# Attention readout stage: some transposed context chunks arrive by DMA, laid out on the host, instead of through TensorE, with the semaphore counts adapted

A Trainium2 kernel in raw Bass, reviewed for correctness before it was run.

## The reference

~~~python
import numpy as np
import jax
import jax.numpy as jnp
def _softmax(x, axis=-1):
    return jax.nn.softmax(x, axis=axis)
def _gelu(x):
    return jax.nn.gelu(x, approximate=True)
def _silu(x):
    return jax.nn.silu(x)
def _sigmoid(x):
    return jax.nn.sigmoid(x)
def _layernorm(x, axis=-1, eps=1e-05):
    m = jnp.mean(x, axis=axis, keepdims=True)
    v = jnp.var(x, axis=axis, keepdims=True)
    return (x - m) / jnp.sqrt(v + eps)
def _scatter_add(tgt, idx, src, axis=0):
    return tgt.at[idx].add(src)
def _segment_sum(src, seg, n):
    return jax.ops.segment_sum(src, seg, n)
kernel_name = 'mk_perceiver_d1_seqx_r2_f409d2'
def setup_inputs(seed: int=0):
    np.random.seed(seed)
    _w = jnp.asarray
    def _rec_inputs():
        import jax
        import jax.numpy as jnp
        _rk = jax.random.key(seed)
        x = -0.000125 + 0.9999 * jax.random.normal(jax.random.fold_in(_rk, 1), (32, 32, 1024), jnp.float32)
        _lenS = 32 - jax.random.randint(jax.random.fold_in(_rk, 7), (32,), 0, max(1, 32 // 4) + 1, jnp.int32)
        _lenS2 = 257 - jax.random.randint(jax.random.fold_in(_rk, 8), (32,), 0, max(1, 257 // 4) + 1, jnp.int32)
        _ctx_2048P = jax.random.normal(jax.random.fold_in(_rk, 11), (32, 16, 1024), jnp.float32)
        _ctx_2048c = jax.random.dirichlet(jax.random.fold_in(_rk, 511), 0.3 * jnp.ones((16,), jnp.float32), (32, 257))
        _ctx_2048t = jnp.einsum('bsk,bkd->bsd', _ctx_2048c, _ctx_2048P)
        _ctx_2048t = _ctx_2048t * jax.lax.rsqrt(jnp.mean(jnp.square(_ctx_2048t)) + 1e-12) * 0.953939
        ctx_2048 = -0.000514642 + 1.00011 * (_ctx_2048t + 0.3 * jax.random.normal(jax.random.fold_in(_rk, 611), (32, 257, 1024), jnp.float32))
        _validS = jnp.arange(32)[None, :] < _lenS[:, None]
        _validS2 = jnp.arange(257)[None, :] < _lenS2[:, None]
        _causal = jnp.tril(jnp.ones((32, 32), dtype=bool))
        mask_BxS2_bk0 = jnp.logical_not(jnp.broadcast_to(_validS2[:, :], (32, 257)))
        return (x, ctx_2048, mask_BxS2_bk0)
    x, ctx_2048, mask_BxS2_bk0 = _rec_inputs()
    def _L0_xattn_setup():
        import jax, jax.numpy as jnp
        import numpy as np
        key = jax.random.key(seed)
        k1, k2, k3 = jax.random.split(key, 3)
        B, S, D, M = (8, 1024, 1024, 128)
        hidden_states = jax.random.normal(k1, (B, S, D), dtype=jnp.float32)
        memory_tokens = jax.random.normal(k2, (B, M, D), dtype=jnp.float32)
        memory_mask = jax.random.randint(k3, (B, M), 0, 2).astype(jnp.bool_)
        return {'hidden_states': hidden_states, 'memory_tokens': memory_tokens, 'memory_mask': memory_mask}
    _L0_xattn_all = _L0_xattn_setup()
    _L0_xattn_in = {k: v for k, v in _L0_xattn_all.items() if k in ()}
    del _L0_xattn_all
    def _L0_attn_setup():
        import jax, jax.numpy as jnp
        import numpy as np
        D_MODEL = 1024
        NUM_HEADS = 16
        DK = D_MODEL // NUM_HEADS
        key = jax.random.key(seed)
        kx, kq, kk, kv, ko = jax.random.split(key, 5)
        s = 1.0 / np.sqrt(D_MODEL)
        return {'x': jax.random.normal(kx, (4, 1024, D_MODEL), dtype=jnp.float32), 'Wq': jax.random.normal(kq, (D_MODEL, D_MODEL), dtype=jnp.float32) * s, 'Wk': jax.random.normal(kk, (D_MODEL, D_MODEL), dtype=jnp.float32) * s, 'Wv': jax.random.normal(kv, (D_MODEL, D_MODEL), dtype=jnp.float32) * s, 'Wo': jax.random.normal(ko, (D_MODEL, D_MODEL), dtype=jnp.float32) * s}
    _L0_attn_all = _L0_attn_setup()
    _L0_attn_in = {k: v for k, v in _L0_attn_all.items() if k in ('Wq', 'Wk', 'Wv', 'Wo')}
    del _L0_attn_all
    def _L0_ffn_setup():
        import jax, jax.numpy as jnp
        import numpy as np
        DIM_IN = 1024
        DIM_HIDDEN = 4096
        key = jax.random.key(seed)
        k_x, k_g, k_u, k_d = jax.random.split(key, 4)
        s_in = 1.0 / np.sqrt(DIM_IN)
        s_hid = 1.0 / np.sqrt(DIM_HIDDEN)
        x = jax.random.normal(k_x, (4, 1024, DIM_IN), dtype=jnp.float32)
        w_gate = jax.random.uniform(k_g, (DIM_HIDDEN, DIM_IN), jnp.float32, -s_in, s_in)
        w_up = jax.random.uniform(k_u, (DIM_HIDDEN, DIM_IN), jnp.float32, -s_in, s_in)
        w_down = jax.random.uniform(k_d, (DIM_IN, DIM_HIDDEN), jnp.float32, -s_hid, s_hid)
        return {'x': x, 'w_gate': w_gate, 'w_up': w_up, 'w_down': w_down}
    _L0_ffn_all = _L0_ffn_setup()
    _L0_ffn_in = {k: v for k, v in _L0_ffn_all.items() if k in ('w_gate', 'w_up', 'w_down')}
    del _L0_ffn_all
    return {'x': x, 'ctx_2048': ctx_2048, 'mask_BxS2_bk0': mask_BxS2_bk0, 'L0_attn_Wq': _L0_attn_in['Wq'], 'L0_attn_Wk': _L0_attn_in['Wk'], 'L0_attn_Wv': _L0_attn_in['Wv'], 'L0_attn_Wo': _L0_attn_in['Wo'], 'L0_ffn_w_gate': _L0_ffn_in['w_gate'], 'L0_ffn_w_up': _L0_ffn_in['w_up'], 'L0_ffn_w_down': _L0_ffn_in['w_down']}
def reference(x, ctx_2048, mask_BxS2_bk0, L0_attn_Wq, L0_attn_Wk, L0_attn_Wv, L0_attn_Wo, L0_ffn_w_gate, L0_ffn_w_up, L0_ffn_w_down):
    import jax
    import jax.numpy as jnp
    def _L0_xattn_ref(hidden_states, memory_tokens, memory_mask):
        import jax, jax.numpy as jnp
        import numpy as np
        B, S, D = hidden_states.shape
        scale = 1.0 / jnp.sqrt(jnp.asarray(D, hidden_states.dtype))
        scores = jnp.einsum('bsd,bmd->bsm', hidden_states, memory_tokens) * scale
        neg_inf = jnp.asarray(-1e+30, scores.dtype)
        scores = jnp.where(memory_mask[:, None, :], scores, neg_inf)
        attn = jax.nn.softmax(scores, axis=-1)
        readout = jnp.einsum('bsm,bmd->bsd', attn, memory_tokens)
        valid_b = jnp.any(memory_mask, axis=-1)
        out = jnp.where(valid_b[:, None, None], readout, jnp.zeros_like(readout))
        return out
    def _L0_attn_ref(x, Wq, Wk, Wv, Wo):
        import jax, jax.numpy as jnp
        import numpy as np
        D_MODEL = 1024
        NUM_HEADS = 16
        DK = D_MODEL // NUM_HEADS
        B, S, D = x.shape
        H, dk = (NUM_HEADS, DK)
        q = (x @ Wq.T).reshape(B, S, H, dk).transpose(0, 2, 1, 3)
        k = (x @ Wk.T).reshape(B, S, H, dk).transpose(0, 2, 1, 3)
        v = (x @ Wv.T).reshape(B, S, H, dk).transpose(0, 2, 1, 3)
        scores = jnp.einsum('bhqd,bhkd->bhqk', q, k) / jnp.sqrt(jnp.float32(dk))
        causal = jnp.tril(jnp.ones((S, S), dtype=bool))
        scores = jnp.where(causal, scores, jnp.finfo(scores.dtype).min)
        probs = jax.nn.softmax(scores, axis=-1)
        attn = jnp.einsum('bhqk,bhkd->bhqd', probs, v)
        attn = attn.transpose(0, 2, 1, 3).reshape(B, S, D)
        return attn @ Wo.T
    def _L0_ffn_ref(x, w_gate, w_up, w_down):
        import jax, jax.numpy as jnp
        import numpy as np
        DIM_IN = 1024
        DIM_HIDDEN = 4096
        gate = jnp.einsum('bsd,hd->bsh', x, w_gate)
        up = jnp.einsum('bsd,hd->bsh', x, w_up)
        gated = jax.nn.silu(gate) * up
        return jnp.einsum('bsh,dh->bsd', gated, w_down)
    x = x + _L0_xattn_ref(_layernorm(x, axis=-1), ctx_2048, mask_BxS2_bk0)
    x = x + _L0_attn_ref(_layernorm(x, axis=-1), L0_attn_Wq, L0_attn_Wk, L0_attn_Wv, L0_attn_Wo)
    x = x + _L0_ffn_ref(_layernorm(x, axis=-1), L0_ffn_w_gate, L0_ffn_w_up, L0_ffn_w_down)
    return x
_drawn_inputs = setup_inputs
def setup_inputs(seed=0):
    import zlib
    import numpy as np
    out = dict(_drawn_inputs(seed))
    spreads = {}
    factors = {}
    for name, (base, spread) in spreads.items():
        noise = np.random.default_rng([zlib.crc32(name.encode()), seed]).standard_normal(out[name].shape)
        drawn = base * np.exp(spread * noise) if base else spread * noise
        out[name] = jnp.asarray(drawn.astype(out[name].dtype))
    for name, factor in factors.items():
        out[name] = (out[name] * factor).astype(out[name].dtype)
    return out
~~~

## The kernel before

This version passed the check below.

Parts that the change does not touch are left out, as marked.

~~~python
from contextlib import ExitStack
import concourse.bass as bass
from concourse import mybir
ALU = mybir.AluOpType
ACT = mybir.ActivationFunctionType
AX = mybir.AxisListType
F32 = mybir.dt.float32
F32R = mybir.dt.float32r
U8 = mybir.dt.uint8
P = 128
B, S, D, M = 32, 32, 1024, 257
MB = M // P * P
MT = MB // P
NT = B * S // P
BT = P // S
KD = D // P
HALF = 512
UNIT = 2048
H, DK = 16, 64
HG = 4
NG = H // HG
FT = HG * DK // P
DH = 4096
NC = DH // 256
SLOTS = 4
BIG = 1e30
CAUSAL_FILL = -3e38
EPS = 1e-5
RING = 3
KP = KD // 2
SC, PT, RO = 4, 5, 6
ATT_PAIRS = 4 * NG
ATT_USES = ATT_PAIRS // SLOTS
FFN_SLOTS = 3
BLK = 512
RAW_BLOCKS, RAW_SLOTS = 12, 6
WB, HB, BLOCK_SLOTS = 21, 7, 7
PRODUCTS = 14
FIRST_ADDS, ADDS = 2 * NT, 14
def build(nc, x_in, ctx_in, w_in, block_in, mask_in, ext_in, ext_t_in, out):
    stack = ExitStack()
    with stack:
        offsets = {}
        def sb(where, name, shape, dt=F32):
            offsets[name] = nc.sbuf_base
            return where.enter_context(nc.sbuf_tensor(name, shape, dt))
        def sb_at(name, over, at, shape, dt=F32):
            return nc.alloc_sbuf_tensor_at(name, shape, dt, offset=offsets[over] + at)
        def sem(name):
            return stack.enter_context(nc.semaphore(name))
        x = sb(stack, "x", [P, NT, D])
        xn = [sb(stack, f"xn{i}", [P, D]) for i in range(2)]
        ident = sb(stack, "ident", [P, P])
        causal = sb(stack, "causal", [P, S])
        stats = sb(stack, "stats", [P, 2, 6])
# ... lines 56 to 66 left out
        a = ExitStack()
        ctx0 = sb(a, "ctx0", [P, BT, 2, MT, HALF])
        ctx2 = sb(a, "ctx2", [P, BT, 2, MT, HALF])
        cT = [sb(a, f"cT{i}", [P, BT, 2, MB + 2]) for i in range(RING)]
        ctx1 = sb(a, "ctx1", [P, BT, 2, MT, HALF])
        ctx = [ctx0, ctx1, ctx2]
        xt = sb(a, "xt", [P, KD, P])
        pT = sb(a, "pT", [P, MT, P])
# ... lines 75 to 86 left out
        a.close()
        xT_hi = [None, sb(stack, "xT_hi1", [P, KD, HALF], F32R)]
        xT_lo = [None, sb(stack, "xT_lo1", [P, KD, HALF], F32R)]
        xT_hi[0] = sb(stack, "xT_hi0", [P, KD, HALF], F32R)
        xT_lo[0] = sb(stack, "xT_lo0", [P, KD, HALF], F32R)
# ... lines 92 to 120 left out
        KB = 1024
# ... lines 122 to 133 left out
        ps = stack.enter_context(nc.psum_tensor("ps", [P, 8, HALF], F32))
        x_full = [sem(f"x_full{i}") for i in range(4)]
        ctx_full = [[sem(f"ctx_full{i}_{h}") for h in range(2)] for i in range(RING)]
        first_full = [[sem(f"first_full{h}_{b}") for b in range(BT)] for h in range(2)]
        ext_column = sem("ext_column")
        inv_ready = sem("inv_ready")
        ext_weighted = sem("ext_weighted")
        ext_added = sem("ext_added")
        mask_full = sem("mask_full")
        ext_full = [sem(f"ext_full{i}") for i in range(2)]
        ext_t_full = sem("ext_t_full")
        stored = sem("stored")
        raw_full = [sem(f"raw_full{i}") for i in range(SLOTS)]
        split_done = [sem(f"split_done{i}") for i in range(SLOTS)]
        hi_done = sem("hi_done")
        const_done = sem("const_done")
        dve_first = sem("dve_first")
        dve_own = sem("dve_own")
        next_var_ready = sem("next_var_ready")
        next_scale_ready = sem("next_scale_ready")
        next_ready = sem("next_ready")
        next_psum = sem("next_psum")
        next_act_done = sem("next_act_done")
        next_dve_done = sem("next_dve_done")
        c_psum = sem("c_psum")
        c_act_done = sem("c_act_done")
        c_dve_done = sem("c_dve_done")
        scores_done = sem("scores_done")
        scores_read = sem("scores_read")
        top_ready = sem("top_ready")
        exp_done = sem("exp_done")
        pt_psum = sem("pt_psum")
        pt_ready = sem("pt_ready")
        readout_done = sem("readout_done")
        readout_free = sem("readout_free")
        var_ready = sem("var_ready")
        pow_done = sem("pow_done")
        mean_scaled = sem("mean_scaled")
        scale_ready = sem("scale_ready")
        xn_ready = sem("xn_ready")
# ... lines 174 to 212 left out
        c_done = sem("c_done")
        gate_silu = sem("gate_silu")
        hid_summed = sem("hid_summed")
        hid_diff = sem("hid_diff")
        hid_hi = sem("hid_hi")
        hid_lo = sem("hid_lo")
        hid_lo_late = sem("hid_lo_late")
        pair_done = sem("pair_done")
        def sg(half):
            return xn[0][:, half * HALF:(half + 1) * HALF]
        def gf(half):
            return xn[1][:, half * HALF:(half + 1) * HALF]
        block = stack.enter_context(nc.Block())
        def by_act(c):
            return 2 if c % KP == 2 else 3
        def act_before(c):
            return c // KP * 11 + (0, 3, 6, 8)[c % KP]
        def dve_before(c):
            return c * BT - act_before(c)
        ROW_BANKS = (6, 6, 0, 2, 6, 2, 6, 2)
        LAST_READOUT = 0
        def row_buffer(t):
            return xn[0 if t and t % 2 == 0 else 1]
        TURN_BANKS = (2, 2, 2, 2, 2, 2, 2, 6)
        TURN_AFTER = (None, 0, 1, 2, 3, 4, 5, None)
        Q_BANKS = (0, 1, 4, 5)
        K_BANKS = (2, 3, 6, 7)
        HEADS = slice(0, FT * P)
        UNIT_BANKS = (0, 2, 0, 1, 0, 3, 2)
        UNIT_STARTS = (True, True, False, True, False, True, False)
        PARTS = ((0, 0), (1, 1), (1, 0), (0, 1))
        Y = 4
        X = 0
        DOWN_BANKS = (X, Y, X, Y, X, Y, X)
        DOWN_STARTS = (True, True, False, True, False, False, False)
        ADD_TO = ((0, 0), (0, 0), (0, 1), (1, 1), (1, 1), (0, 1), (1, 0))
        ADDED_TWICE = {1: 0, 4: 3, 5: 2}
# ... lines 250 to 254 left out
        def w_slot(n):
            return (n if n < 14 else 14 + 2 * (n - 14)) % BLOCK_SLOTS
        def h_slot(k):
            return (15 + 2 * k) % BLOCK_SLOTS
        def raw_of(unit, i):
            return (4 * unit + i) % RAW_SLOTS
        def raw_count(c, unit, i):
            return ((c - 1) * 2 + (1 + (4 * unit + i) // RAW_SLOTS)) * 16
        def hidden(tensor, part):
            i, j = part
            return tensor[:, i, j * HALF:(j + 1) * HALF]
        def token_tile(halves, t):
            return halves[t // 4][:, :, t % 4 * P:(t % 4 + 1) * P]
        @block.sync
        def _(sync):
            def context(t, h, b):
                return sync.dma_start(ctx[t % RING][:, b, h, :, :], ctx_in[(t * 2 + h) * BT + b])
            def tile(t):
                sync.dma_start(x[:, t, :], x_in[:, t, :]).then_inc(x_full[t % 4], 16)
                for h in range(2):
                    for b in range(BT):
                        context(t, h, b).then_inc(ctx_full[t % RING][h], 16)
            def extra_rows(t):
                sync.dma_start(ext_row[t % 2][:, :], ext_in[t]).then_inc(ext_full[t % 2], 16)
            for b in range(BT):
                context(0, 0, b).then_inc(first_full[0][b], 16)
            sync.dma_start(x[:, 0, :], x_in[:, 0, :]).then_inc(x_full[0], 16)
            for b in range(BT):
                context(0, 1, b).then_inc(first_full[1][b], 16)
            extra_rows(0)
            for t in range(1, RING):
                tile(t)
            extra_rows(1)
            for t in range(RING, NT):
                if t == NT - 1:
                    sync.dma_start(raw[0][:, :], w_in[0]).then_inc(raw_full[0], 16)
                sync.wait_ge(readout_done, t - RING + 1)
                tile(t)
                sync.wait_ge(ext_added, t - RING + 1)
                extra_rows(t - 1)
            sync.wait_ge(ext_added, NT - 2)
            extra_rows(NT - 1)
            sync.wait_ge(scores_done, NT * KP)
            sync.dma_start(raw[1][:, :], w_in[1]).then_inc(raw_full[1], 16)
            sync.wait_ge(readout_done, NT)
            for i in (2, 3):
                sync.dma_start(raw[i][:, :], w_in[i]).then_inc(raw_full[i], 16)
            with sync.Fori(1, NG) as g:
                for i in range(SLOTS):
                    sync.wait_ge(split_done[i], g)
                    sync.dma_start(raw[i][:, :], w_in[g * SLOTS + i]).then_inc(raw_full[i], 16)
            for i in range(FFN_SLOTS):
                sync.wait_ge(split_done[i], ATT_USES)
                sync.dma_start(raw[i][:, :], w_in[ATT_PAIRS + i]).then_inc(raw_full[i], 16)
            def blocks(c, first, last):
                for j in range(first, last):
                    slot = j % RAW_SLOTS
                    sync.dma_start(blk[slot][:, :], block_in[(c - 1) * RAW_BLOCKS + j])\
                        .then_inc(blk_full[slot], 16)
            def second_blocks(c):
# ... lines 315 to 356 left out
        def _(pool):
# ... lines 358 to 361 left out
            pool.affine_select(out=ident[:, :], in_=ident[:, :], compare_op=ALU.not_equal, fill=1.0,
                               base=0, pattern=[[-1, P]], channel_multiplier=1).then_inc(const_done, 1)
            for b in range(BT):
                q = slice(b * S, (b + 1) * S)
                pool.wait_ge(const_done, 4 + b)
# ... lines 367 to 375 left out
                pool.wait_ge(var_ready, count)
                pool.tensor_tensor(rstd[:, t, :], mean_var[:, t, 1:2], minus_half[:, 0:1], ALU.pow)\
                    .then_inc(pow_done, 1)
                pool.wait_ge(pow_done, count)
                pool.tensor_tensor(shift[:, t, :], mean_var[:, t, 0:1], rstd[:, t, :], ALU.mult)\
                    .then_inc(mean_scaled, 1)
                pool.wait_ge(mean_scaled, count)
                pool.tensor_scalar(shift[:, t, :], shift[:, t, :], -1.0, 1.0, ALU.mult, ALU.mult)\
                    .then_inc(scale_ready, 1)
            def weights(slot, pair, wslot):
                pool.wait_ge(hi_done, pair + 1)
                pool.tensor_tensor(w_lo[wslot][:, :], raw[slot][:, :], w_hi[wslot][:, :].bitcast(F32),
                                   ALU.subtract).then_inc(split_done[slot], 1)
            def ext_columns(t, j):
                c = t * KP + j
                if c == 0:
                    pool.wait_ge(ext_t_full, 16)
                pool.wait_ge(c_psum, c * BT + 1)
                pool.tensor_copy(cT[c % RING][:, :, :, MB],
                                 extT[:, 2 * j:2 * j + 2, t * BT:(t + 1) * BT].rearrange("p e b -> p b e"))\
                    .then_inc(ext_column, 1)
            def first_queries(parts):
                pool.wait_ge(hi_done, 1)
                for part in parts:
                    cols = slice(part * HALF, (part + 1) * HALF)
                    ins = pool.tensor_tensor(w_lo[0][:, cols], raw[0][:, cols],
                                             w_hi[0][:, cols].bitcast(F32), ALU.subtract)
                    if part == 3:
                        ins.then_inc(split_done[0], 1)
            def add_extra(t):
                pool.wait_ge(ext_weighted, t + 1)
                for half in range(2):
                    cols = slice(half * HALF, (half + 1) * HALF)
                    ins = pool.tensor_tensor(x[:, t, cols], x[:, t, cols], ext_row[t % 2][:, cols], ALU.add)
                ins.then_inc(ext_added, 1)
            pool.wait_ge(const_done, 4 + BT)
            next_scale(0)
            for j in range(3):
# ... lines 414 to 416 left out
            for t in range(NT):
# ... lines 418 to 427 left out
                elif t + 1 < NT:
                    first_queries(range(0, 2))
                    ext_columns(t + 1, 3)
                    scales(1, t)
                else:
                    first_queries(range(2, 4))
                    add_extra(t)
# ... lines 435 to 444 left out
            def first_gate(parts):
                for part in parts:
                    cols = slice(part * HALF, (part + 1) * HALF)
                    ins = pool.tensor_tensor(w_lo[0][:, cols], raw[0][:, cols],
                                             w_hi[0][:, cols].bitcast(F32), ALU.subtract)
                    if part < 3:
                        ins.then_inc(gate_split, 1)
                    else:
                        ins.then_inc(split_done[0], 1)
            for t in range(4):
# ... lines 455 to 520 left out
            def hidden_sum(dst, one, other):
                pool.tensor_tensor(dst, one, other, ALU.subtract).then_inc(hid_diff, 1)
            A11, A12, A21, A22 = [hidden(hid, part) for part in ((0, 0), (1, 0), (0, 1), (1, 1))]
            pool.wait_ge(h_ready, 4)
            with pool.Fori(1, NC) as c:
                for u in range(2):
                    unit(c, u)
                down_unit(c)
                split_before(c, WB)
        @block.scalar
        def _(act):
            act.dma_start(extT[:, :, :], ext_t_in).then_inc(ext_t_full, 16)
            def next_turned(t):
                act.wait_ge(next_psum, t + 1)
                act.activation(flat(xt[:, 0:4, :]), ps[:, RO, :], ACT.Copy).then_inc(next_act_done, 1)
            def context(t, j):
                c = t * KP + j
                for b in range(by_act(c)):
                    act.wait_ge(c_psum, c * BT + b + 1)
                    act.activation(cT[c % RING][:, b, :, 0:MB], ps[:, b, :].rearrange("p (e m) -> p e m", e=2), ACT.Copy)\
                        .then_inc(c_act_done, 1)
            def exps(t):
                act.wait_ge(top_ready, t + 1)
                act.activation(prob[:, :], sc_sb[:, :], ACT.Exp, bias=neg_top[:, 0:1],
                               accum_out=total[:, 0:1]).then_inc(exp_done, 1)
            def probabilities(t):
                act.wait_ge(pt_psum, t + 1)
                act.activation(flat(pT[:, :, :]), ps[:, PT, 0:MB], ACT.Copy).then_inc(pt_ready, 1)
            def weigh_extra(t):
                act.wait_ge(inv_ready, t + 1)
                act.wait_ge(ext_full[t % 2], (t // 2 + 1) * 16)
                row = ext_row[t % 2]
                act.activation(row[:, :], row[:, :], ACT.Copy, scale=prob_ext[:, 0:1]).then_inc(ext_weighted, 1)
            def row_normalise(t):
# ... lines 555 to 572 left out
            context(0, 0)
            act.dma_start(mask[:, :, :], mask_in).then_inc(mask_full, 16)
            context(0, 1)
            next_turned(0)
# ... lines 577 to 681 left out
            def first_hidden(n):
                k, half = n // 2, n % 2
                act.wait_ge(gu_done, 3 if n == 1 else n + 1)
                act.activation(sg(half), ps[:, 2 * n, :], ACT.Silu).then_inc(silu_done, 1)
                act.wait_ge(h_done, n + 1)
# ... lines 687 to 706 left out
            def hidden_high(c, k):
# ... lines 708 to 711 left out
                elif k in (4, 5):
                    act.wait_ge(hid_diff, (c - 1) * 2 + (k - 3))
                else:
                    act.wait_ge(c_done, (c - 1) * 8 + {0: 5, 1: 7, 6: 6}[k])
                act.activation(b_hi[h_slot(k)][:, :], src, ACT.Copy).then_inc(hid_hi, 1)
# ... lines 717 to 725 left out
            def chunk(c, last=False):
# ... lines 727 to 767 left out
                hidden_high(c, 6)
                if not last:
                    block_high(c + 1, 0)
                    for place in (4, 5, 6):
# ... lines 772 to 796 left out
        def _(pe):
# ... lines 798 to 802 left out
                for k in range(KD):
                    mm = pe.transpose(ps[:, banks + k // 4, (k % 4) * P:(k % 4 + 1) * P],
                                      src[:, k * P:(k + 1) * P], ident[:, :])
                return mm
            def next_turn(t):
                pe.wait_ge(next_ready, t + 1)
                if t > 1:
                    pe.wait_ge(readout_free, t - 1)
                if t == NT - 1:
                    pe.wait_ge(xt_ready, 1)
                turn(xn[0], RO).then_inc(next_psum, 1)
            def context(t, j):
                c = t * KP + j
                if t and j % 2 == 0:
                    pe.wait_ge(ctx_full[t % RING][j // 2], (t // RING + (t % RING > 0)) * BT * 16)
                for b in range(BT):
                    if t == 0 and j % 2 == 0:
                        pe.wait_ge(first_full[j // 2][b], 16)
                    if c:
                        if b < by_act(c - 1):
                            pe.wait_ge(c_act_done, act_before(c - 1) + b + 1)
                        else:
                            pe.wait_ge(c_dve_done, dve_before(c - 1) + b - by_act(c - 1) + 1)
                    for e in range(2):
                        at = (2 * j + e) % 4 * P
                        for m in range(MT):
                            mm = pe.transpose(ps[:, b, e * MB + m * P:e * MB + (m + 1) * P],
                                              ctx[t % RING][:, b, j // 2, m, at:at + P], ident[:, :])
                    mm.then_inc(c_psum, 1)
            def scores_of(t, j):
                c = t * KP + j
                pe.wait_ge(c_act_done, act_before(c + 1))
                pe.wait_ge(c_dve_done, dve_before(c + 1))
                pe.wait_ge(ext_column, c + 1)
                if j == 0:
                    pe.wait_ge(next_act_done, t + 1)
                    pe.wait_ge(next_dve_done, t + 1)
                    if t:
                        pe.wait_ge(scores_read, t)
                for e in range(2):
                    k = 2 * j + e
                    for b in range(BT):
                        q = slice(b * S, (b + 1) * S)
                        mm = pe.matmul(ps[q, SC, 0:M], xt[:, k, q], cT[c % RING][:, b, e, 0:M],
                                       start=(k == 0), stop=(k == KD - 1))
                mm.then_inc(scores_done, 1)
            def probabilities(t):
                pe.wait_ge(exp_done, t + 1)
                for m in range(MT):
                    mm = pe.transpose(ps[:, PT, m * P:(m + 1) * P], prob[:, m * P:(m + 1) * P], ident[:, :])
                mm.then_inc(pt_psum, 1)
            def readout(t):
                pe.wait_ge(pt_ready, t + 1)
                if t < NT - 1:
                    pe.wait_ge(next_act_done, t + 2)
                    pe.wait_ge(next_dve_done, t + 2)
                else:
                    pe.wait_ge(xt_ready, 3)
                bank = RO if t < NT - 1 else LAST_READOUT
                for h in range(2):
                    for m in range(MT):
                        for b in range(BT):
                            q = slice(b * S, (b + 1) * S)
                            mm = pe.matmul(ps[q, bank + h, :], pT[:, m, q], ctx[t % RING][:, b, h, m, :],
                                           start=(m == 0), stop=(m == MT - 1), skip_group_check=True)
                mm.then_inc(readout_done, 1)
            def turn_rows(t):
# ... lines 870 to 872 left out
                elif t < 4:
                    pe.wait_ge(c_act_done, act_before(NT * KP))
                    pe.wait_ge(c_dve_done, dve_before(NT * KP))
                else:
                    pe.wait_ge(xt_ready, {4: 2, 5: 4, 6: 5, 7: 6}[t])
                turn(row_buffer(t), ROW_BANKS[t]).then_inc(xt_psum, 1)
# ... lines 879 to 912 left out
            def norm_tile(n, t):
                pe.wait_ge(xn_ready, NT + t + 1)
                if TURN_AFTER[t] is not None:
                    pe.wait_ge(xt_ready, NT + TURN_AFTER[t] + 1)
                turn(xn[t % 2], TURN_BANKS[t]).then_inc(xt_psum, 1)
# ... lines 918 to 935 left out
            def group(g, last=False):
# ... lines 937 to 944 left out
                def values(t):
                    W = HG * DK
                    if t == 0:
                        pe.wait_ge(q_kept, g * 4 + 4)
                    else:
                        pe.wait_ge(v_kept, g * 8 + t)
                    for k in range(KD):
# ... lines 952 to 1036 left out
            def down(c):
                pe.wait_ge(split_done[2], c + (ATT_USES + 1))
                for i in range(2 * NT):
# ... lines 1040 to 1044 left out
                    if i < 8:
                        pe.wait_ge(h_done, c * 4 + (i // 2 + 1))
                    else:
                        pe.wait_ge(down_added, c * 16 + (i - 7))
                    for k in range(2):
# ... lines 1050 to 1064 left out
            TOKENS = ((xT_hi[0], xT_lo[0], 0), (xT_hi[1], xT_lo[1], 0), (w_hi[0], w_lo[0], None),
                      (xT_hi[0], xT_lo[0], 4), (t3_hi, t3_lo, None), (w_hi[1], w_lo[1], None),
                      (xT_hi[1], xT_lo[1], 4))
            TURNED = (0, 2, 3, 0, 1, 4, 0)
            def token_side(place, s):
                hi, lo, first = TOKENS[place]
                if first is None:
                    return hi[:, s * HALF:(s + 1) * HALF], lo[:, s * HALF:(s + 1) * HALF]
                return hi[:, first + s, :], lo[:, first + s, :]
            def unit(c, u):
                for place in range(7):
# ... lines 1076 to 1084 left out
                    if place == 1:
                        if u == 0:
                            pe.wait_ge(down_added, added(c - 1, 5, 1))
                            pe.wait_ge(down_added, FIRST_ADDS)
                        else:
                            pe.wait_ge(c_done, (c - 1) * 8 + 4)
                    if place in (2, 4):
                        pe.wait_ge(part_kept, (c - 1) * 6 + (3 * u + place // 2))
                    if place == 6:
                        if u == 0:
                            pe.wait_ge(c_done, (c - 1) * 8 + 2)
                        else:
                            pe.wait_ge(up_added, (c - 1) * 4 + 2)
                    for s in range(4):
# ... lines 1099 to 1105 left out
            def down_unit(c):
                for place in range(7):
                    w, h = w_slot(14 + place), h_slot(place)
                    pe.wait_ge(block_lo, (c - 1) * WB + (15 + place))
                    if place < 4:
                        pe.wait_ge(hid_lo, (c - 1) * 4 + (place + 1))
                    else:
                        pe.wait_ge(hid_lo_late, (c - 1) * 3 + (place - 3))
                    if place == 1:
                        pe.wait_ge(c_done, c * 8)
                    for i in range(4):
                        if i % 2 == 0 and place != 1:
                            pe.wait_ge(down_added, added(c, place - 2, i // 2) if place else added(c - 1, 6, i // 2))
                        stat = [part[:, i * P:(i + 1) * P] for part in (b_hi[h], b_lo[h])]
                        moving = b_hi[w][:, :], b_lo[w][:, :]
                        for m, (a, b) in enumerate(((0, 0), (0, 1), (1, 0))):
# ... lines 1122 to 1131 left out
        def _(dve):
# ... lines 1133 to 1142 left out
            def next_stats(t):
                dve.wait_ge(x_full[t % 4], (t // 4 + 1) * 16)
                noted(both_stats(stats_next, t))
                noted_wait()
                noted(dve.bn_aggr(mean_var_next[:, :], stats_next[:, :, :]))
                noted_wait()
                dve.tensor_scalar(var_next[:, :], mean_var_next[:, 1:2], EPS, None, ALU.add)\
                    .then_inc(next_var_ready, 1)
            def next_normalise(t):
                dve.wait_ge(next_scale_ready, t + 1)
                if t:
                    dve.wait_ge(next_psum, t)
                dve.tensor_scalar(xn[0][:, :], x[:, t, :], mean_var_next[:, 0:1], rstd_next[:, :],
                                  ALU.subtract, ALU.mult).then_inc(next_ready, 1)
            def next_turned(t):
                dve.wait_ge(next_psum, t + 1)
                dve.tensor_copy(flat(xt[:, 4:8, :]), ps[:, RO + 1, :]).then_inc(next_dve_done, 1)
            def context(t, j):
                c = t * KP + j
                for b in range(by_act(c), BT):
                    dve.wait_ge(c_psum, c * BT + b + 1)
                    dve.tensor_copy(cT[c % RING][:, b, :, 0:MB], ps[:, b, :].rearrange("p (e m) -> p e m", e=2))\
                        .then_inc(c_dve_done, 1)
            def fills(t):
                dve.tensor_reduce(valid[:, t, :], mask[:, t, :], AX.X, ALU.max)
                noted(dve.tensor_scalar(fill[:, :], mask[:, t, :], BIG, -BIG, ALU.mult, ALU.add))
            def softmax(t):
                dve.wait_ge(scores_done, (t + 1) * KP)
                noted_wait()
                dve.scalar_tensor_tensor(out=sc_sb[:, :], in0=ps[:, SC, 0:M], scalar=D ** -0.5,
                                         in1=mask[:, t, :], op0=ALU.mult, op1=ALU.mult)\
                    .then_inc(scores_read, 1)
                dve.wait_ge(scores_read, t + 1)
                noted(dve.tensor_tensor(sc_sb[:, :], sc_sb[:, :], fill[:, :], ALU.add))
                noted_wait()
                dve.tensor_reduce(neg_top[:, :], sc_sb[:, :], AX.X, ALU.max, negate=True)\
                    .then_inc(top_ready, 1)
            def sums(t):
                dve.wait_ge(exp_done, t + 1)
                noted(dve.reciprocal(inv[:, :], total[:, :]))
                noted_wait()
                noted(dve.tensor_scalar(inv_valid[:, :], inv[:, :], valid[:, t, :], None, ALU.mult))
                noted_wait()
                dve.tensor_tensor(prob_ext[:, :], prob[:, MB:M], inv_valid[:, :], ALU.mult)\
                    .then_inc(inv_ready, 1)
            def add_readout(t):
                dve.wait_ge(readout_done, t + 1)
                dve.wait_ge(inv_ready, t + 1)
                dve.wait_ge(ext_added, t + 1)
                bank = RO if t < NT - 1 else LAST_READOUT
                for half in range(2):
                    part = x[:, t, half * HALF:(half + 1) * HALF]
                    ins = dve.scalar_tensor_tensor(out=part, in0=ps[:, bank + half, :],
                                                   scalar=inv_valid[:, 0:1], in1=part, op0=ALU.mult,
                                                   op1=ALU.add)
                ins.then_inc(readout_free, 1)
            def row_stats(t):
# ... lines 1200 to 1203 left out
                noted_wait()
                dve.tensor_scalar(mean_var[:, t, 1:2], mean_var[:, t, 1:2], EPS, None, ALU.add)\
                    .then_inc(var_ready, 1)
            def row_lo(t):
# ... lines 1208 to 1257 left out
            def tile_stats(t):
# ... lines 1259 to 1261 left out
                settle()
                dve.tensor_scalar(mean_var[:, t, 1:2], mean_var[:, t, 1:2], EPS, None, ALU.add)\
                    .then_inc(var_ready, 1)
            def turned_lo(n, t):
# ... lines 1266 to 1269 left out
            def add_projected(g, t):
                dve.wait_ge(wo_done, g * 8 + (t + 1))
                for half in range(2):
                    part = x[:, t, half * HALF:(half + 1) * HALF]
                    ins = dve.tensor_tensor(part, ps[:, 6 + half, :], part, ALU.add)
                ins.then_inc(wo_free, 1)
            def group(g, last=False):
# ... lines 1277 to 1280 left out
                def mask_scores(st):
# ... lines 1282 to 1291 left out
                    dve.tensor_reduce(att_neg[two][:, :],
                                      flat3(att[two]).rearrange("p (h k) -> p h k", h=HG), AX.X,
                                      ALU.max, negate=True).then_inc(att_top_ready, 1)
                def turn_probabilities(st):
                    two = st % 2
# ... lines 1297 to 1351 left out
            dve.wait_ge(z_zero, 2)
            dve.wait_ge(const_done, 4 + BT)
            start = own[0]
            base = at.base
# ... lines 1356 to 1371 left out
            def first_add(first, last):
                for i in range(first, last):
                    t, half = i // 2, i % 2
                    part = x[:, t, half * HALF:(half + 1) * HALF]
                    dve.wait_ge(down_done, i + 1)
                    dve.tensor_tensor(part, ps[:, i % 8, :], part, ALU.add).then_inc(down_added, 1)
            inputs = (slice(0, 4), slice(4, 8))
            def b_side(half, j):
# ... lines 1380 to 1384 left out
            def combine(dst, one, other, op, raw=False):
                ins = dve.tensor_tensor(dst, one, other, op)
                if raw:
                    ins.then_inc(t_raw, 1)
                else:
                    ins.then_inc(t_own, 1)
                    step[0] += 1
# ... lines 1392 to 1427 left out
            SUM_OF = ((1, 0, 1), (2, 2, 0), (3, 2, 3), (2, 1, 2))
            def gather(c, u, i):
                bank, k, to = SUM_OF[i]
                if i == 1:
                    dve.wait_ge(part_kept, (c - 1) * 6 + (3 * u + 3))
                else:
                    dve.wait_ge(product_done, (c - 1) * PRODUCTS + (7 * u + i + 4))
                if u == 0:
                    dve.tensor_tensor(hidden(hid, PARTS[i]), ps[:, Y + bank, :], kept[k][:, :], ALU.add)\
                        .then_inc(c_done, 1)
                else:
                    dve.tensor_tensor(ps[:, Y + to, :], ps[:, Y + bank, :], kept[k][:, :], ALU.add)\
                        .then_inc(up_added, 1)
# ... lines 1441 to 1451 left out
            def add(c, place, q):
# ... lines 1453 to 1456 left out
                bank = DOWN_BANKS[place] + 2 * q
                part = part_of_x(place, q)
                dve.tensor_tensor(part, ps[:, bank:bank + 2, :], part, ALU.add).then_inc(down_added, 1)
            A11, A12, A21, A22 = [hidden(hid, part) for part in ((0, 0), (1, 0), (0, 1), (1, 1))]
            with dve.Fori(1, NC) as c:
                for i in range(4):
# ... lines 1463 to 1482 left out
GROUP_MARKS = 16
def flat(ap):
    n = len(ap.shape)
    names = "abcd"[:n - 1]
    return ap if n == 2 else ap.rearrange(f"p {' '.join(names)} -> p ({' '.join(names)})")
def flat3(t):
    return t[:, :, :, :].rearrange("p a b c -> p (a b c)")
def tile_psum(ps, bank):
    return ps[:, bank:bank + 2, :].rearrange("p e (k n) -> p (e k) n", n=P)
def kernel(x, ctx_2048, mask_BxS2_bk0, L0_attn_Wq, L0_attn_Wk, L0_attn_Wv, L0_attn_Wo,
           L0_ffn_w_gate, L0_ffn_w_up, L0_ffn_w_down):
    import numpy as np
    import concourse.bacc as bacc
    from concourse.bass_utils import run_bass_kernel_spmd
    ctx, msk = np.asarray(ctx_2048), np.asarray(mask_BxS2_bk0)
    halves = ctx[:, :MB].reshape(NT, BT, MT, P, 2, HALF).transpose(0, 4, 1, 3, 2, 5)\
        .reshape(NT * 2 * BT, P, MT, HALF)
    def tiles_of(w, first, n):
        part = np.asarray(w)[first * P:(first + n) * P]
        return part.reshape(n, P, KD, P).transpose(3, 0, 2, 1).reshape(P, -1)
    def moving(w, first, n):
        part = np.asarray(w)[first * P:(first + n) * P]
        return part.reshape(n * P, KD, P).transpose(2, 1, 0).reshape(P, -1)
    def by_input(w, first, n):
        part = np.asarray(w)[:, first * P:(first + n) * P]
        return part.reshape(D, n, P).transpose(2, 1, 0).reshape(P, -1)
    pairs = []
    for g in range(NG):
        pairs += [tiles_of(L0_attn_Wq, g * FT, FT), tiles_of(L0_attn_Wk, g * FT, FT),
                  moving(L0_attn_Wv, g * FT, FT), by_input(L0_attn_Wo, g * FT, FT)]
    for j in (0, 1):
        pairs.append(np.concatenate([tiles_of(L0_ffn_w_gate, j, 1), tiles_of(L0_ffn_w_up, j, 1)], 1))
    pairs.append(by_input(L0_ffn_w_down, 0, 2))
    def a_blocks(w, c):
        part = np.asarray(w)[2 * c * P:(2 * c + 2) * P].reshape(2, P, 2, 4, P).transpose(0, 2, 4, 3, 1)
        return [part[i, j].reshape(P, BLK) for i, j in ((0, 0), (1, 0), (1, 1), (0, 1))]
    def d_blocks(w, c):
        part = np.asarray(w)[:, 2 * c * P:(2 * c + 2) * P].reshape(2, HALF, 2, P).transpose(2, 0, 3, 1)
        return [part[i, j] for i, j in ((0, 0), (0, 1), (1, 1), (1, 0))]
    blocks = []
    for c in range(1, NC):
        blocks += a_blocks(L0_ffn_w_gate, c) + a_blocks(L0_ffn_w_up, c) + d_blocks(L0_ffn_w_down, c)
    by_token = np.broadcast_to(msk[:, None, :], (B, S, M))
    arrays = {
        "x": np.ascontiguousarray(np.asarray(x).reshape(NT, P, D).transpose(1, 0, 2)),
        "ctx": np.ascontiguousarray(halves),
        "w": np.ascontiguousarray(np.stack(pairs)),
        "blocks": np.ascontiguousarray(np.stack(blocks)),
        "mask": np.ascontiguousarray(by_token.reshape(NT, P, M).transpose(1, 0, 2)),
        "ext": np.ascontiguousarray(np.broadcast_to(ctx[:, MB][:, None, :], (B, S, D)).reshape(NT, P, D)),
        "ext_t": np.ascontiguousarray(ctx[:, MB].T.reshape(KD, P, B).transpose(1, 0, 2)),
    }
    nc = bacc.Bacc("TRN2", target_bir_lowering=False, num_devices=1)
    args = [nc.dram_tensor(f"in_{n}", arr.shape, mybir.dt.from_np(arr.dtype), kind="ExternalInput").ap()
            for n, arr in arrays.items()]
    out = nc.dram_tensor("out", (B * S, D), F32, kind="ExternalOutput").ap()
    build(nc, *args, out)
    r = run_bass_kernel_spmd(nc, [{f"in_{n}": arr for n, arr in arrays.items()}], core_ids=[0])
    return r.results[0]["out"].reshape(B, S, D)
~~~

## The change

The cross-attention stage turns every context chunk on TensorE and copies it out of PSUM into the three-slot `cT` ring. This version takes five late chunks, listed in `LOADED`, out of that path: the host lays them out already transposed, including the 257th column, and the sync queue loads each into its ring slot once the slot's last scores are done. TensorE, ScalarE, VectorE and GpSimd skip those chunks. The counts behind `c_psum`, `c_act_done`, `c_dve_done` and `ext_column` are recomputed over the chunks that are still turned.

~~~diff
--- before.py
+++ after.py
@@ -36,9 +36,10 @@
 RAW_BLOCKS, RAW_SLOTS = 12, 6
 WB, HB, BLOCK_SLOTS = 21, 7, 7
 PRODUCTS = 14
 FIRST_ADDS, ADDS = 2 * NT, 14
-def build(nc, x_in, ctx_in, w_in, block_in, mask_in, ext_in, ext_t_in, out):
+LOADED = ((5, 0), (6, 0), (6, 1), (7, 0), (7, 1))
+def build(nc, x_in, ctx_in, w_in, block_in, mask_in, ext_in, ext_t_in, turned_in, out):
     stack = ExitStack()
     with stack:
         offsets = {}
         def sb(where, name, shape, dt=F32):
@@ -154,8 +155,9 @@
         next_ready = sem("next_ready")
         next_psum = sem("next_psum")
         next_act_done = sem("next_act_done")
         next_dve_done = sem("next_dve_done")
+        turned_full = sem("turned_full")
         c_psum = sem("c_psum")
         c_act_done = sem("c_act_done")
         c_dve_done = sem("c_dve_done")
         scores_done = sem("scores_done")
@@ -224,12 +226,16 @@
             return xn[1][:, half * HALF:(half + 1) * HALF]
         block = stack.enter_context(nc.Block())
         def by_act(c):
             return 2 if c % KP == 2 else 3
+        def by_pe(c):
+            return (c // KP, c % KP) not in LOADED
+        def turned_before(c):
+            return sum(by_pe(i) for i in range(c))
         def act_before(c):
-            return c // KP * 11 + (0, 3, 6, 8)[c % KP]
+            return sum(by_act(i) for i in range(c) if by_pe(i))
         def dve_before(c):
-            return c * BT - act_before(c)
+            return turned_before(c) * BT - act_before(c)
         ROW_BANKS = (6, 6, 0, 2, 6, 2, 6, 2)
         LAST_READOUT = 0
         def row_buffer(t):
             return xn[0 if t and t % 2 == 0 else 1]
@@ -273,8 +279,15 @@
                 sync.dma_start(x[:, t, :], x_in[:, t, :]).then_inc(x_full[t % 4], 16)
                 for h in range(2):
                     for b in range(BT):
                         context(t, h, b).then_inc(ctx_full[t % RING][h], 16)
+            def loaded(t):
+                for j in range(KP):
+                    if (t, j) in LOADED:
+                        c = t * KP + j
+                        sync.wait_ge(scores_done, c - RING + 1)
+                        sync.dma_start(cT[c % RING][:, :, :, :], turned_in[LOADED.index((t, j))])\
+                            .then_inc(turned_full, 16)
             def extra_rows(t):
                 sync.dma_start(ext_row[t % 2][:, :], ext_in[t]).then_inc(ext_full[t % 2], 16)
             for b in range(BT):
                 context(0, 0, b).then_inc(first_full[0][b], 16)
@@ -288,11 +301,17 @@
             for t in range(RING, NT):
                 if t == NT - 1:
                     sync.dma_start(raw[0][:, :], w_in[0]).then_inc(raw_full[0], 16)
                 sync.wait_ge(readout_done, t - RING + 1)
-                tile(t)
+                sync.dma_start(x[:, t, :], x_in[:, t, :]).then_inc(x_full[t % 4], 16)
+                for b in range(BT):
+                    context(t, 0, b).then_inc(ctx_full[t % RING][0], 16)
+                loaded(t - 1)
+                for b in range(BT):
+                    context(t, 1, b).then_inc(ctx_full[t % RING][1], 16)
                 sync.wait_ge(ext_added, t - RING + 1)
                 extra_rows(t - 1)
+            loaded(NT - 1)
             sync.wait_ge(ext_added, NT - 2)
             extra_rows(NT - 1)
             sync.wait_ge(scores_done, NT * KP)
             sync.dma_start(raw[1][:, :], w_in[1]).then_inc(raw_full[1], 16)
@@ -387,11 +406,13 @@
                 pool.tensor_tensor(w_lo[wslot][:, :], raw[slot][:, :], w_hi[wslot][:, :].bitcast(F32),
                                    ALU.subtract).then_inc(split_done[slot], 1)
             def ext_columns(t, j):
                 c = t * KP + j
+                if not by_pe(c):
+                    return
                 if c == 0:
                     pool.wait_ge(ext_t_full, 16)
-                pool.wait_ge(c_psum, c * BT + 1)
+                pool.wait_ge(c_psum, turned_before(c) * BT + 1)
                 pool.tensor_copy(cT[c % RING][:, :, :, MB],
                                  extT[:, 2 * j:2 * j + 2, t * BT:(t + 1) * BT].rearrange("p e b -> p b e"))\
                     .then_inc(ext_column, 1)
             def first_queries(parts):
@@ -534,10 +555,12 @@
                 act.wait_ge(next_psum, t + 1)
                 act.activation(flat(xt[:, 0:4, :]), ps[:, RO, :], ACT.Copy).then_inc(next_act_done, 1)
             def context(t, j):
                 c = t * KP + j
+                if not by_pe(c):
+                    return
                 for b in range(by_act(c)):
-                    act.wait_ge(c_psum, c * BT + b + 1)
+                    act.wait_ge(c_psum, turned_before(c) * BT + b + 1)
                     act.activation(cT[c % RING][:, b, :, 0:MB], ps[:, b, :].rearrange("p (e m) -> p e m", e=2), ACT.Copy)\
                         .then_inc(c_act_done, 1)
             def exps(t):
                 act.wait_ge(top_ready, t + 1)
@@ -814,27 +837,33 @@
             def context(t, j):
                 c = t * KP + j
                 if t and j % 2 == 0:
                     pe.wait_ge(ctx_full[t % RING][j // 2], (t // RING + (t % RING > 0)) * BT * 16)
+                if not by_pe(c):
+                    return
+                before = max((i for i in range(c) if by_pe(i)), default=None)
                 for b in range(BT):
                     if t == 0 and j % 2 == 0:
                         pe.wait_ge(first_full[j // 2][b], 16)
-                    if c:
-                        if b < by_act(c - 1):
-                            pe.wait_ge(c_act_done, act_before(c - 1) + b + 1)
+                    if before is not None:
+                        if b < by_act(before):
+                            pe.wait_ge(c_act_done, act_before(before) + b + 1)
                         else:
-                            pe.wait_ge(c_dve_done, dve_before(c - 1) + b - by_act(c - 1) + 1)
+                            pe.wait_ge(c_dve_done, dve_before(before) + b - by_act(before) + 1)
                     for e in range(2):
                         at = (2 * j + e) % 4 * P
                         for m in range(MT):
                             mm = pe.transpose(ps[:, b, e * MB + m * P:e * MB + (m + 1) * P],
                                               ctx[t % RING][:, b, j // 2, m, at:at + P], ident[:, :])
                     mm.then_inc(c_psum, 1)
             def scores_of(t, j):
                 c = t * KP + j
-                pe.wait_ge(c_act_done, act_before(c + 1))
-                pe.wait_ge(c_dve_done, dve_before(c + 1))
-                pe.wait_ge(ext_column, c + 1)
+                if by_pe(c):
+                    pe.wait_ge(c_act_done, act_before(c + 1))
+                    pe.wait_ge(c_dve_done, dve_before(c + 1))
+                    pe.wait_ge(ext_column, turned_before(c + 1))
+                else:
+                    pe.wait_ge(turned_full, (LOADED.index((t, j)) + 1) * 16)
                 if j == 0:
                     pe.wait_ge(next_act_done, t + 1)
                     pe.wait_ge(next_dve_done, t + 1)
                     if t:
@@ -1158,10 +1187,12 @@
                 dve.wait_ge(next_psum, t + 1)
                 dve.tensor_copy(flat(xt[:, 4:8, :]), ps[:, RO + 1, :]).then_inc(next_dve_done, 1)
             def context(t, j):
                 c = t * KP + j
+                if not by_pe(c):
+                    return
                 for b in range(by_act(c), BT):
-                    dve.wait_ge(c_psum, c * BT + b + 1)
+                    dve.wait_ge(c_psum, turned_before(c) * BT + b + 1)
                     dve.tensor_copy(cT[c % RING][:, b, :, 0:MB], ps[:, b, :].rearrange("p (e m) -> p e m", e=2))\
                         .then_inc(c_dve_done, 1)
             def fills(t):
                 dve.tensor_reduce(valid[:, t, :], mask[:, t, :], AX.X, ALU.max)
@@ -1496,8 +1527,11 @@
     from concourse.bass_utils import run_bass_kernel_spmd
     ctx, msk = np.asarray(ctx_2048), np.asarray(mask_BxS2_bk0)
     halves = ctx[:, :MB].reshape(NT, BT, MT, P, 2, HALF).transpose(0, 4, 1, 3, 2, 5)\
         .reshape(NT * 2 * BT, P, MT, HALF)
+    def turned(t, j):
+        part = ctx[t * BT:(t + 1) * BT, :, j * 2 * P:(j + 1) * 2 * P].reshape(BT, M, 2, P).transpose(3, 0, 2, 1)
+        return np.pad(part, ((0, 0), (0, 0), (0, 0), (0, MB + 2 - M)))
     def tiles_of(w, first, n):
         part = np.asarray(w)[first * P:(first + n) * P]
         return part.reshape(n, P, KD, P).transpose(3, 0, 2, 1).reshape(P, -1)
     def moving(w, first, n):
@@ -1530,8 +1564,9 @@
         "blocks": np.ascontiguousarray(np.stack(blocks)),
         "mask": np.ascontiguousarray(by_token.reshape(NT, P, M).transpose(1, 0, 2)),
         "ext": np.ascontiguousarray(np.broadcast_to(ctx[:, MB][:, None, :], (B, S, D)).reshape(NT, P, D)),
         "ext_t": np.ascontiguousarray(ctx[:, MB].T.reshape(KD, P, B).transpose(1, 0, 2)),
+        "turned": np.ascontiguousarray(np.stack([turned(t, j) for t, j in LOADED])),
     }
     nc = bacc.Bacc("TRN2", target_bir_lowering=False, num_devices=1)
     args = [nc.dram_tensor(f"in_{n}", arr.shape, mybir.dt.from_np(arr.dtype), kind="ExternalInput").ap()
             for n, arr in arrays.items()]
~~~

## The check

The check is the build for the chip, then a run in the instruction-level simulator with its race detector on. The run must end, and the outputs must be finite and agree with the reference within bounds. The ways it can end:

A. it passes
B. a data race: two accesses to the same memory (SBUF, PSUM or DRAM) that nothing orders, a PSUM bank conflict among them
C. a semaphore race: a wait that different increments can meet, or an increment or clear that is not ordered with a wait and can change what the wait sees
D. deadlock or hang: instructions wait on each other for ever, whether the build finds the cycle, the simulator stops, or the run times out
E. NaN or inf turns up in an output or on the way
F. wrong values: finite, but they differ from the reference by more than the check allows
G. a read of memory that was never written or still holds another tile's data, or an access out of bounds
H. the build refuses the kernel: no space, an operand or instruction that the hardware rules do not allow, or a check of the builder such as low-precision accumulation
I. the chip stops the program with an error

## The review, before the run

With `KP` = 4, `LOADED` is c = 20, 24, 25, 28, 29, in ring slots 2, 0, 1, 1, 2.

**Completion of the new loads (least trust).** All five DMAs increment one semaphore, `turned_full`. PE waits `(LOADED.index((t, j)) + 1) * 16`, that is 16, 32, 48, 64, 80. Such a wait is sound only if the next DMA on the semaphore cannot start before the wait has passed or the loads it counts have landed. Issue is gated by `sync.wait_ge(scores_done, c - RING + 1)`, which gives 18, 22, 23, 26, 27.
- Wait 16 (c=20): the next DMA needs `scores_done` >= 22, so c=20 has already been scored. Ordered.
- Wait 32 (c=24): PE reaches it after c=23, at `scores_done` = 24. The DMA for c=25 needs only 23. Nothing holds it back until the wait of 32 passes, so both transfers can be in flight.
- Wait 48 (c=25): the next DMA needs 26, after c=25. Ordered.
- Wait 64 (c=28): PE reaches it at `scores_done` = 28. The DMA for c=29 needs only 27. Same overlap as at 32.
- Wait 80 is the total. Sound.

The Trainium skill's "DMA: Bandwidth & Descriptors" says that a transfer's 16 increments come from engines that finish independently, and that one queue does not give FIFO completion. Before wait 32, the first load has given 16. The missing 16 can be, say, 10 from c=24 and 6 from c=25. PE would then score c=24 while part of `cT[0]` is still old.

The older code avoids this pattern. `first_full[h][b]` has one semaphore per DMA although all are issued in order on sync. `raw_full` and `blk_full` are per slot. The four DMAs that share a `ctx_full` are awaited only as a total of `BT * 16`. Nothing equivalent closes waits 32 and 64.

**Reuse of `cT` slots.** The gate `c - RING + 1` means chunk c-3 has been scored. `scores_of` waits for the ACT, DVE and Pool writers of chunk c-3, or for its load, before reading. When a turned chunk follows a loaded one in a slot (23 after 20), the copiers wait on `c_psum`. The PE transposes behind that count should follow `scores_of(c-3)` in program order, as the passing version already required. Safe.

**Counts.** `turned_before(c) * BT` matches the `c_psum` increments. `act_before` sums 3, 3, 2, 3 over turned chunks only, and `dve_before` is the remainder. `ext_column` waits use `turned_before(c + 1)`, matching the early return in `ext_columns`. Safe.

**PSUM banks 0 to 3.** `before` picks the last turned chunk, so PE waits for its actual copiers bank by bank. `turn_rows` takes its totals from the same functions. Safe.

**Context halves.** The `ctx_full` wait stands ahead of the early return in PE's `context`, so readout still waits for both halves. Safe.

**Deadlock.** In sync's trip t=6 the wait is for c=17, in t=7 for c=22, and after the loop for c=26. The transfers queued behind those waits include the later `cT` loads, later context halves, `x[:, 7, :]`, `extra_rows` 5, 6 and 7, and the `raw` loads. Scoring the chunk that a wait is for needs none of the transfers behind that wait. `scores_of` for the loaded chunks needs only DMAs already issued. No cycle found.

**Layout.** `turned` gives (P, BT, 2, 257), padded to 258, with feature j*256 + e*128 + p. The PE path produces the same feature, (2j+e)*128 + p, and column 256 equals the old `extT` value. The dtype stays float32. The `arrays` order matches `build`'s new `turned_in`. Safe.

**Overlay after the stage.** `raw[1]` loads after `scores_done` reaches 32, behind all five `turned_full` waits. Safe.

**Numerics and build.** The host transposition moves the same values; no new engine operand form appears, and there is only one extra semaphore.

Chances: A 0.24, B 0.07, C 0.60, D 0.04, E 0.005, F 0.02, G 0.01, H 0.01, I 0.005.

Forecast: C

## The result

The version failed with a semaphore race.

~~~text
SemaphoreRace: PE (I-2676) waits for semaphore $145 turned_full >= 32, which can be met by SP (I-173) (incremented it to 32) and also by SP (I-175) (incremented it to 48): on hardware the wait may pass after either.
~~~

## The repair

A later version passed the same check. Against the failing version:

~~~diff
--- before.py
+++ after.py
@@ -150,19 +150,19 @@
         const_done = sem("const_done")
         dve_first = sem("dve_first")
         dve_own = sem("dve_own")
         next_var_ready = sem("next_var_ready")
         next_scale_ready = sem("next_scale_ready")
         next_ready = sem("next_ready")
         next_psum = sem("next_psum")
         next_act_done = sem("next_act_done")
         next_dve_done = sem("next_dve_done")
-        turned_full = sem("turned_full")
+        turned_full = [sem(f"turned_full{i}") for i in range(len(LOADED))]
         c_psum = sem("c_psum")
         c_act_done = sem("c_act_done")
         c_dve_done = sem("c_dve_done")
         scores_done = sem("scores_done")
         scores_read = sem("scores_read")
         top_ready = sem("top_ready")
         exp_done = sem("exp_done")
         pt_psum = sem("pt_psum")
         pt_ready = sem("pt_ready")
@@ -279,20 +279,20 @@
                 sync.dma_start(x[:, t, :], x_in[:, t, :]).then_inc(x_full[t % 4], 16)
                 for h in range(2):
                     for b in range(BT):
                         context(t, h, b).then_inc(ctx_full[t % RING][h], 16)
             def loaded(t):
                 for j in range(KP):
                     if (t, j) in LOADED:
                         c = t * KP + j
                         sync.wait_ge(scores_done, c - RING + 1)
-                        sync.dma_start(cT[c % RING][:, :, :, :], turned_in[LOADED.index((t, j))])\
-                            .then_inc(turned_full, 16)
+                        n = LOADED.index((t, j))
+                        sync.dma_start(cT[c % RING][:, :, :, :], turned_in[n]).then_inc(turned_full[n], 16)
             def extra_rows(t):
                 sync.dma_start(ext_row[t % 2][:, :], ext_in[t]).then_inc(ext_full[t % 2], 16)
             for b in range(BT):
                 context(0, 0, b).then_inc(first_full[0][b], 16)
             sync.dma_start(x[:, 0, :], x_in[:, 0, :]).then_inc(x_full[0], 16)
             for b in range(BT):
                 context(0, 1, b).then_inc(first_full[1][b], 16)
             extra_rows(0)
             for t in range(1, RING):
@@ -856,19 +856,19 @@
                                               ctx[t % RING][:, b, j // 2, m, at:at + P], ident[:, :])
                     mm.then_inc(c_psum, 1)
             def scores_of(t, j):
                 c = t * KP + j
                 if by_pe(c):
                     pe.wait_ge(c_act_done, act_before(c + 1))
                     pe.wait_ge(c_dve_done, dve_before(c + 1))
                     pe.wait_ge(ext_column, turned_before(c + 1))
                 else:
-                    pe.wait_ge(turned_full, (LOADED.index((t, j)) + 1) * 16)
+                    pe.wait_ge(turned_full[LOADED.index((t, j))], 16)
                 if j == 0:
                     pe.wait_ge(next_act_done, t + 1)
                     pe.wait_ge(next_dve_done, t + 1)
                     if t:
                         pe.wait_ge(scores_read, t)
                 for e in range(2):
                     k = 2 * j + e
                     for b in range(BT):
                         q = slice(b * S, (b + 1) * S)
~~~

## Why

**The fault.** The five loads in `loaded` all increment one semaphore, with `.then_inc(turned_full, 16)`. PE tells them apart only by running total, with `pe.wait_ge(turned_full, (LOADED.index((t, j)) + 1) * 16)`. A total of 32 identifies the second load only if the third cannot add to the semaphore before the second has landed.

The gate on issue is `sync.wait_ge(scores_done, c - RING + 1)`. It protects the ring slot that is about to be overwritten, and orders the count only where the next load is at least `RING` chunks later. With `RING` = 3 and `KP` = 4:

- The second load is (6, 0), c = 24. It goes into `cT[0]` once `scores_done` is at least 22.
- The third load is (6, 1), c = 25. It goes into `cT[1]` once `scores_done` is at least 23.
- PE reaches the wait for 32 in `scores_of(6, 0)`. Chunks 0 to 23 have then been issued, and completing them brings `scores_done` to 24.

Sync can therefore issue the third load while the second is in flight and before PE has passed its wait. Nothing on the sync queue between these two loads waits for the second load to land.

The message says the same in semaphore values. The increment to 32 is the second load's and the increment to 48 is the third's. Both can meet `turned_full >= 32`, and nothing makes the third come after the wait.

**The other waits, by the same arithmetic.** Waits 16 and 48 are closed. The next load needs `scores_done` at 22 or 26, which PE can reach only after passing those waits. Wait 80 has no later increment. Wait 64 is open like wait 32: the load of c = 29 needs 27, while PE waits for c = 28 when the earlier chunks have brought the count to 28. The tool reported only wait 32, so the race at wait 64 rests on this arithmetic alone.

**The repair.** `turned_full` becomes a list, `[sem(f"turned_full{i}") for i in range(len(LOADED))]`. Load `n` increments `turned_full[n]`, and PE waits with `pe.wait_ge(turned_full[LOADED.index((t, j))], 16)`. These three edits belong together. Each semaphore now has one writer, one full increment of 16 and one wait for 16, so no other transfer can contribute to the wait.

This is a cure and does more than silence the checker. Two loads may still be in flight together, but they land in different ring slots and are counted apart. The line `n = LOADED.index((t, j))` only names the index for reuse.

The repair leaves the slot gate, the `by_pe` returns, `turned_before`, `act_before`, `dve_before`, the `before` lookup and the host's `turned` layout as they were. The later version passed with all of them, so none of them caused this failure.

**Not settled.** Raising the gate so that the next load waits for the previous chunk's scores would also order the count, at the price of overlap; that was not run. The evidence does not show how often stale data would actually be read on a chip.

## On a chip

Yes: by the Trainium skill's "DMA: Bandwidth & Descriptors", a DMA's 16 increments come from engines that finish independently, and two in-flight DMAs on one semaphore were seen on trn2 to let a wait pass over stale data. Here PE could score c = 24 while part of `cT[0]` still holds chunk 21, which would give wrong scores; the page and the code's slot arithmetic support this, but no chip run of this kernel is shown.

## The review in hindsight

The review was right, and its cause is the one the tool reported. The deciding step was to set each cumulative wait on `turned_full` beside the gate of the next DMA: "Wait 32 (c=24): PE reaches it after c=23, at `scores_done` = 24. The DMA for c=25 needs only 23."

That comparison covered all five waits separately. It cleared 16, 48 and 80 and left 32 and 64 open, and the tool named 32. The comparison with `first_full[h][b]`, which has one semaphore per DMA on the same queue, also pointed at the form the repair took.

The areas it cleared (counts over turned chunks, banks, ring reuse, deadlock and layout) went unchanged into the version that passed.

## What to carry to other kernels

When several DMAs share one semaphore and a consumer waits on running totals, check for each total that the next DMA cannot be issued until that wait has passed or the DMAs it counts have landed. A gate that frees the destination slot does not by itself order the count: in a ring of several slots it can let the next transfer start early. Issue order on one queue does not help, because completions are not FIFO. Give each transfer that can be in flight at the same time its own semaphore, or wait only for a total to which no later transfer can contribute before the transfers it counts have landed.
